# A change to a kernel

A Trainium2 kernel in raw Bass. Each change is traced through the code before it is run; then its result is given, and at the end why.

## The inputs

From the reference program:

~~~python
kernel_name = 'mk_cond_seq_d2_seqx_r4_13ce27'
~~~

The reference program's inputs, by name, type and shape:

~~~text
x: float32 [16, 256, 256]
cond_1024: float32 [16, 256]
mask_BxSxSx11_ik0: int32 [16, 256, 256, 11]
L0_cond_W_self: float32 [256, 512]
L0_cond_b_self: float32 [256]
L0_cond_w_bias: float32 [11]
L0_cond_b_bias: float32 []
L0_cond_Wq: float32 [2, 256, 256]
L0_cond_bq: float32 [2, 256]
L0_cond_Wk: float32 [2, 256, 256]
L0_cond_bk: float32 [2, 256]
L0_cond_Wout: float32 [2, 16, 16, 256]
L0_cond_bout: float32 [2, 256]
L1_cond_mat_qkv_w: float32 [768, 256]
L1_cond_q_bias: float32 [256]
L1_cond_v_bias: float32 [256]
L1_cond_scale_mul: float32 [1, 16, 1, 1]
L1_cond_proj_w: float32 [256, 256]
L1_cond_proj_b: float32 [256]
L1_cond_ada_w: float32 [1536, 256]
L1_cond_ada_b: float32 [1536]
L1_cond_fc1_w: float32 [1024, 256]
L1_cond_fc1_b: float32 [1024]
L1_cond_fc2_w: float32 [256, 1024]
L1_cond_fc2_b: float32 [256]
~~~

## The kernel

This version passes the check below. Parts that the changes do not touch are left out, as marked.

~~~python
from contextlib import ExitStack
import concourse.bass as bass
from concourse import mybir
from concourse.alu_op_type import AluOpType as ALU
F32 = mybir.dt.float32
BF16 = mybir.dt.bfloat16
F32R = mybir.dt.float32r
I32 = mybir.dt.int32
ACT = mybir.ActivationFunctionType
AX_X = mybir.AxisListType.X
P = 128
B, N, F = 16, 256, 256
T = N // P
C2 = F // P
H, HD = 16, 16
HT = P // HD
M, L = 20, 11
# ... lines 18 to 31 left out
def ge(eng, sem, value):
    if not isinstance(value, int) or value > 0:
        eng.wait_ge(sem, value)
# ... lines 35 to 44 left out
def loads(b, par):
    return (b - par) * 8 + 16
def following(f):
    return None if f is None or (isinstance(f, int) and f == B - 1) else f + 1
def build(nc, t):
    with ExitStack() as top:
        def alloc(scope, name, shape, dt=F32):
            return scope.enter_context(nc.sbuf_tensor(name, shape, dt))
        def sems(scope, *names):
            return [scope.enter_context(nc.semaphore(n)) for n in names]
        ps = top.enter_context(nc.psum_tensor("ps", [P, 8, 512], F32))
        x_res = alloc(top, "x_res", [P, B * T, F])
        ident = alloc(top, "ident", [P, P])
        ident_b = alloc(top, "ident_b", [P, P], BF16)
        ones = alloc(top, "ones", [P, P])
        neg_half = alloc(top, "neg_half", [P, 2 * T])
        ln_eps = alloc(top, "ln_eps", [P, 2 * T])
        zero = alloc(top, "zero", [P, 1])
        head_of_row = alloc(top, "head_of_row", [P, HT])
        w_qkv = alloc(top, "w_qkv", [P, C2, 3 * F])
        w_proj = alloc(top, "w_proj", [P, C2, F])
        with ExitStack() as loaded:
            w_fc1 = alloc(loaded, "w_fc1", [P, C2, DFF])
            w_fc2 = alloc(loaded, "w_fc2", [P, DFF // P, F])
        w1_low = alloc(top, "w1_low", [P, C2 * DFF], F32R)
        w2_low = alloc(top, "w2_low", [P, DFF * C2], F32R)
        ada = alloc(top, "ada", [P, 6 * C2, B])
        bias_qk = alloc(top, "bias_qk", [P, 2 * F])
        b_v = alloc(top, "b_v", [P, C2])
        b_proj = alloc(top, "b_proj", [P, C2])
        b_fc1 = alloc(top, "b_fc1", [P, DFF // P])
# ... lines 76 to 82 stand in the diff
        mean_var = alloc(early, "mean_var", [P, T, 2])
        var_eps = alloc(early, "var_eps", [P, T])
        rstd = alloc(early, "rstd", [P, T])
        x_hat = alloc(early, "x_hat", [P, T, F])
        x1T = alloc(early, "x1T", [P, 2, C2, N])
        qk = alloc(early, "qk", [P, T, 2 * F])
        squares = alloc(early, "squares", [P, T, 2 * F])
# ... lines 90 to 97 left out
        w_ada = alloc(early, "w_ada", [P, C2, 6 * F])
        parts = w_ada[:].rearrange("p k n -> p (k n)").bitcast(BF16).rearrange("p (a w s n) -> p a w s n", a=2, w=2, s=3)
        ones_b = alloc(early, "ones_b", [P, H * N * 2 // P], BF16)
        ada_in, = sems(top, "ada_in")
        xT_in, adj_in = (sems(top, f"{n}_even", f"{n}_odd") for n in ("xT_in", "adj_in"))
        with ExitStack() as graph:
            w_x = alloc(graph, "w_x", [P, C2, F])
            w_q = alloc(graph, "w_q", [P, 2, C2, F])
            b_self = alloc(graph, "b_self", [P, C2])
            b_q = alloc(graph, "b_q", [P, 2, C2])
            b_out = alloc(graph, "b_out", [P, 2, C2])
            b_out_sum = alloc(graph, "b_out_sum", [P, C2])
            w_label = alloc(graph, "w_label", [P, L])
            b_label = alloc(graph, "b_label", [P, 1])
            q_cond = alloc(graph, "q_cond", [P, C2, B])
            k_all = alloc(graph, "k_all", [P, 2 * C2, B * M])
# ... lines 114 to 119 stand in the diff
                w_c = alloc(setup, "w_c", [P, C2, F])
                w_k = alloc(setup, "w_k", [P, 2, C2, F])
                w_o = alloc(setup, "w_o", [P, 2, C2, F])
                b_k = alloc(setup, "b_k", [P, 2, C2])
                condT = alloc(setup, "condT", [P, C2, B])
# ... lines 125 to 131 left out
                (consts_set, first_in, kv_in, small_in, exp_made, sig_made, silu_made, cond_mm,
                 cond_out, sum20_mm, nz_made, cond20_made, feat20_mm, feat20_made, kv_mm, kv_out,
                 chain, clamped, place_clamped, place_exp) = sems(
                    setup, "consts_set", "first_in", "kv_in", "small_in", "exp_made", "sig_made",
                    "silu_made", "cond_mm", "cond_out", "sum20_mm", "nz_made", "cond20_made",
# ... lines 137 to 140 left out
                def _(sp):
                    sp.dma_start(condT[:], t["condT"].rearrange("(k p) b -> p k b", p=P)).then_inc(first_in, 16)
                    sp.dma_start(w_c[:], t["w_selfT"][F:2 * F, :].rearrange("(k p) n -> p k n", p=P)).then_inc(first_in, 16)
                    sp.dma_start(w_x[:], t["w_selfT"][0:F, :].rearrange("(k p) n -> p k n", p=P)).then_inc(first_in, 16)
                    for k in range(C2):
                        sp.dma_start(x20[:, k, :].rearrange("p (b m) -> p b m", m=M),
                                     t["xT"][k * P:(k + 1) * P, :].rearrange("p (b n) -> p b n", b=B)[:, :, 0:M]
# ... lines 148 to 152 left out
                    sp.dma_start(xT[:, 0], t["xT"][:, 0:N].rearrange("(k p) n -> p k n", p=P)).then_inc(xT_in[0], 16)
                    sp.dma_start(adj[:, 0].rearrange("p (t e) -> p t e", t=T),
                                 t["adj"][0:N, :].rearrange("(t p) e -> p t e", p=P)).then_inc(adj_in[0], 16)
                    for dst, src in ((w_qkv, t["w_qkvT"]), (w_proj, t["w_projT"]), (w_fc1, t["w_fc1T"]),
                                     (w_fc2, t["w_fc2T"])):
                        sp.dma_start(dst[:], src.rearrange("(k p) n -> p k n", p=P)).then_inc(late_weights, 16)
                    for dst, src in ((b_v, t["b_v"]), (b_proj, t["b_proj"]), (b_fc1, t["b_fc1"]), (b_fc2, t["b_fc2"])):
                        sp.dma_start(dst[:], src).then_inc(late_weights, 16)
                    sp.wait_ge(kv_in, 48)
                    sp.wait_ge(small_in, 13 * 16)
                @block.gpsimd
                def _(pool):
                    nc.gpsimd.memset(ident[:], 0.0).then_inc(chain, 1)
# ... lines 166 to 171 stand in the diff
                    nc.gpsimd.memset(three_halves[:], 1.5).then_inc(chain, 1)
                    pool.wait_ge(chain, 4)
                    nc.gpsimd.affine_select(out=ident[:], in_=ident[:], compare_op=ALU.not_equal, fill=1.0, base=0,
                                            pattern=[[-1, P]], channel_multiplier=1).then_inc(consts_set, 1)
# ... lines 176 to 181 left out
                    nc.gpsimd.tensor_copy(ident_b[:], ident[:]).then_inc(consts_set, 1)
                    nc.gpsimd.tensor_scalar(row_head[:], head_of_row[:], 1.0 / 3.0, 0.0, ALU.mult, ALU.add).then_inc(consts_set, 1)
                @block.scalar
                def _(act):
                    for dst, src in ((b_self, t["b_self"]), (b_ada, t["b_ada"])):
# ... lines 187 to 192 left out
                    act.dma_start(bias_qk[:, 0:F], t["b_qkv_q"].partition_broadcast(P)).then_inc(small_in, 16)
                    for e in range(2):
                        for i in range(2):
                            act.dma_start(place_offset[e::2, i:i + 1], t["scale_mul"][8 * e + 4 * i:8 * e + 4 * i + 4].unsqueeze(1)
# ... lines 197 to 204 left out
                    for c in range(2 * C2):
                        act.wait_ge(kv_mm, 2 * c + 1)
                        nc.scalar.activation(k_all[:, c, :], ps[:, 4, 0:B * M], ACT.Identity,
                                             bias=b_k[:, c // C2, c % C2:c % C2 + 1]).then_inc(kv_out, 1)
                        act.wait_ge(kv_mm, 2 * c + 2)
                        nc.scalar.activation(v_all[:, c, :], ps[:, 5, 0:B * M], ACT.Copy).then_inc(kv_out, 1)
                @block.vector
                def _(dve):
                    nc.vector.memset(bias_qk[:, F:2 * F], 0.0).then_inc(late_weights, 16)
                    dve.wait_ge(small_in, 13 * 16)
                    nc.vector.tensor_scalar(scale_in[:], scale_in[:], MAX_SCALE_MUL, None, ALU.min).then_inc(clamped, 1)
                    nc.vector.tensor_scalar(b_q[:], b_q[:], float(HD) ** -0.5, None, ALU.mult).then_inc(clamped, 1)
# ... lines 217 to 223 left out
                    nc.vector.tensor_tensor(silu[:], condT[:], sig[:], ALU.mult).then_inc(silu_made, 1)
# ... lines 225 to 227 left out
                    nc.vector.tensor_scalar(nz20[:], ps[:, 1, 0:B * M], 0.0, None, ALU.not_equal).then_inc(nz_made, 1)
                    dve.wait_ge(nz_made, 1)
                    dve.wait_ge(cond_out, 1)
                    for k in range(C2):
                        nc.vector.tensor_tensor(cond20[:, k, :].rearrange("p (b m) -> p b m", m=M),
                                                nz20[:].rearrange("p (b m) -> p b m", m=M),
                                                q_cond[:, k, :].unsqueeze(2).broadcast_to([P, B, M]), ALU.mult).then_inc(cond20_made, 1)
                    dve.wait_ge(cond20_made, C2)
                    dve.wait_ge(feat20_mm, 1)
                    for k in range(C2):
                        nc.vector.scalar_tensor_tensor(out=feat20[:, k, :], in0=ps[:, 2 + k, 0:B * M], scalar=b_self[:, k:k + 1],
                                                       in1=cond20[:, k, :], op0=ALU.add, op1=ALU.add).then_inc(feat20_made, 1)
                    dve.wait_ge(place_exp, 1)
                    nc.vector.tensor_scalar(place_offset[:], place_offset[:], -2.0 / 3.0, None, ALU.mult).then_inc(place_exp, 1)
                @block.tensor
                def _(pe):
# ... lines 244 to 250 left out
                    for k in range(C2):
                        mm = nc.tensor.matmul(ps[:, 1, 0:B * M], ones[:], x20[:, k, :], start=(k == 0), stop=(k == C2 - 1))
# ... lines 253 to 260 left out
                    for c in range(2 * C2):
                        d, f = c // C2, c % C2
                        for bank, w in ((4, w_k), (5, w_o)):
                            ge(pe, kv_out, 2 * c + bank - 5)
                            for k in range(C2):
                                mm = nc.tensor.matmul(ps[:, bank, 0:B * M], w[:, d, k, f * P:(f + 1) * P], feat20[:, k, :],
                                                      start=(k == 0), stop=(k == C2 - 1))
# ... lines 268 to 273 stand in the diff
                neg_half=neg_half, ln_eps=ln_eps, w_qkv=w_qkv, w_proj=w_proj, bias_qk=bias_qk, b_v=b_v, b_proj=b_proj,
                head_scale=head_scale, late_weights=late_weights, LATE=LATE, place_offset=place_offset, stats=stats,
                mean_var=mean_var, var_eps=var_eps, rstd=rstd, x_hat=x_hat, x1T=x1T, qk=qk, squares=squares, sum_sq=sum_sq,
                minus_half=minus_half, root=root, root_sq=root_sq, root_err=root_err, three_halves=three_halves,
                row_head=row_head, rest=rest, parts=parts)
        attention = top.enter_context(ExitStack())
        g.update(zero=zero, w_fc1=w_fc1, w_fc2=w_fc2, w1_low=w1_low, w2_low=w2_low, b_fc1=b_fc1, b_fc2=b_fc2)
        stages(nc, top, early, attention, t, alloc, sems, ps, g, graph_buffers)
def halves(ps, bank):
    return ps[:, bank, :].rearrange("p (a n) -> p a n", a=2)
def allocate_graph(alloc, scope):
    x_in = alloc(scope, "x_in", [P, 2, T, F])
    weighted = alloc(scope, "weighted", [P, E2 * L])
    count = alloc(scope, "count", [P, E2])
# ... lines 288 to 294 stand in the diff
    v_masked = alloc(scope, "v_masked", [P, 2 * C2, HT, M])
    v_blocks = alloc(scope, "v_blocks", [G4, 2, H // 2, 64])
    scores = alloc(scope, "scores", [P, 2, 2, T, H, M])
    row_max = alloc(scope, "row_max", [P, 2, T, H])
    total = alloc(scope, "row_sum", [P, 2, T, H])
# ... lines 300 to 306 stand in the diff
def norm_moments(nc, stats, mean_var, mv_made):
    for tt in range(T):
        nc.vector.bn_aggr(mean_var[:, tt, :], stats[:, tt, :]).then_inc(mv_made, 1)
def norm_root(pool, nc, b, mean_var, g, var_eps, rstd, mv_made, eps_made, rstd_made):
# ... lines 311 to 313 left out
    nc.gpsimd.tensor_tensor(rstd[:], var_eps[:], g["neg_half"][:, 0:T], ALU.pow).then_inc(rstd_made, 1)
def stages(nc, scope, early, attention, t, alloc, sems, ps, g, graph_buffers):
    x_res, ident, ones, head_of_row = g["x_res"], g["ident"], g["ones"], g["head_of_row"]
    w_x, w_q, b_self, b_q, b_out_sum = g["w_x"], g["w_q"], g["b_self"], g["b_q"], g["b_out_sum"]
# ... lines 318 to 325 stand in the diff
    stats, mean_var, var_eps, rstd, x_hat, x1T = g["stats"], g["mean_var"], g["var_eps"], g["rstd"], g["x_hat"], g["x1T"]
    qk, squares, sum_sq, minus_half, root = g["qk"], g["squares"], g["sum_sq"], g["minus_half"], g["root"]
# ... lines 328 to 337 stand in the diff
    KP = (N + 2) // 3
    parts_dram = nc.dram_tensor("parts_dram", (2, HT, 3, HD, C2 * N), BF16, kind="Internal").ap()
    key_sums = alloc(attention, "key_sums", [P, C2 * KP])
    key_blocks = alloc(attention, "key_blocks", [P, 2, C2, HT, KP], BF16)
# ... lines 342 to 349 left out
    o_tok = alloc(attention, "o_tok", [P, T, F])
# ... lines 351 to 375 left out
    x_hat_f = alloc(scope, "x_hat_f", [P, TT, F])
# ... lines 377 to 382 left out
    result = alloc(scope, "result", [P, 2, T * F])
# ... lines 384 to 388 left out
    w2_parts = [w[:].rearrange("p (k n) -> p k n", n=F) for w in (w2_high, w2_low)]
    (stats_made_f, mv_made_f, eps_made_f, rstd_made_f, xhat_made_f, xt_mm_f, x2_out, x2_high, x2_low, fc1_mm, gelu_made, h_high, h_low,
     fc2_first, fc2_mm, gated_dve, gated_act, back_mm, result_made, w1_split, w2_split, b2_made) = sems(
# ... lines 392 to 394 left out
    stored = sems(scope, "stored_even", "stored_odd")
    (stats_made, mv_made, eps_made, rstd_made, xhat_made, xt_mm, x1_out, qk_mm, qk_out, v_mm, v_out, sq_made, ss_made,
     root_step, qkn_made, qkt_mm, high_made, rest_made, mid_made, low_made, parts_out, low_out, stack_in, s_mm, max_made, m_mm, m_out,
     m_low_in, m_high_in, st_mm, exp_made, pv_mm, os_out, otok_mm, den_made, otok_made, ot_mm, ot_out, proj_mm, proj_out,
     res_mm, res_made, ones_set, key_ones_in, gated_bias, seeded, pairs_made, blocks_made) = sems(
# ... lines 400 to 412 left out
    def feat_at(b):
        return x_res[:, bass.ds(b * T, T), :]
# ... lines 415 to 422 left out
    MAX_BANK = ROW_BANKS[1]
    def groups(b, s):
        return () if b is None else GROUPS_AT[s]
    def group_of(n):
# ... lines 427 to 433 stand in the diff
                ge(sp, lab_w, f - 1)
                ge(sp, cnt_made, f - 1)
                sp.dma_start(adj[:, par].rearrange("p (t e) -> p t e", t=T),
                             t["adj"][bass.ds(f * N, N), :].rearrange("(t p) e -> p t e", p=P)).then_inc(adj_in[par], 16)
            if b is not None:
                ge(sp, x_made, b - 1)
                sp.dma_start(x_in[:, 1 - par], t["x"][bass.ds(b * N, N), :].rearrange("(t p) f -> p t f", p=P)
                             ).then_inc(x_arrived[1 - par], 16)
        turns(graph_turn, sp, 3)
        def max_row(b, par, i):
            sp.wait_ge(m_out, 2 * b + i + 1)
# ... lines 445 to 477 left out
        sp.dma_start(x_in[:, 1], t["x"][(B - 1) * N:B * N, :].rearrange("(t p) f -> p t f", p=P)).then_inc(x_arrived[1], 16)
# ... lines 479 to 481 left out
        sp.dma_start(k_stack[KROWS:KROWS + 1].rearrange("o a h n -> o (a h n)").rearrange("o (p e) -> o p e", p=P),
                     ones_b[:]).then_inc(key_ones_in, 16)
        turns(turn, sp, 4, first=1, last=B + 2)
# ... lines 485 to 488 left out
        for par in range(2):
            sp.wait_ge(stored[par], 16 * (B // 2))
    @block.gpsimd
    def _(pool):
        own = head_of_row[:].unsqueeze(2).broadcast_to([P, HT, M])
        def shift(b, par, d):
            pool.wait_ge(edge_max, 2 * b + d + 1)
            nc.gpsimd.tensor_tensor(scores[:, par, d], scores[:, par, d], row_max[:, d].unsqueeze(3).broadcast_to([P, T, H, M]),
                                    ALU.subtract).then_inc(shifted, 1)
        def normalise(b, par, d):
            pool.wait_ge(rec_made, 2 * b + d + 1)
            nc.gpsimd.tensor_tensor(scores[:, par, d], scores[:, par, d], inverse[:, d].unsqueeze(3).broadcast_to([P, T, H, M]),
                                    ALU.mult).then_inc(norm_made, 1)
        def graph_turn(f, b, c, par):
            if b is not None:
                shift(b, 1 - par, 0)
            if f is not None:
                ge(pool, aff_mm, 2 * (f - 1))
                for k in range(2 * C2):
                    nc.gpsimd.tensor_tensor(k_blocks[:, par, k], k_all[:, k, bass.ds(f * M, M)].unsqueeze(1).broadcast_to([P, HT, M]),
                                            own, ALU.mult).then_inc(kb_made, 1)
            if b is not None:
                shift(b, 1 - par, 1)
            if f is not None:
                ge(pool, vt_mm, 2 * f)
                for k in range(2 * C2):
                    nc.gpsimd.tensor_tensor(v_masked[:, k], v_all[:, k, bass.ds(f * M, M)].unsqueeze(1).broadcast_to([P, HT, M]),
                                            own, ALU.mult).then_inc(vm_made, 1)
            if isinstance(f, int) and f in MOMENTS_AT:
# ... lines 518 to 525 left out
        def newton(f, n):
            old, new = root[(n + 1) % 2], root[n % 2]
            link(f, 4 * n + 1, nc.gpsimd.tensor_tensor(root_sq[:], old[:], old[:], ALU.mult))
            link(f, 4 * n + 2, nc.gpsimd.tensor_tensor(root_err[:], root_sq[:], minus_half[:], ALU.mult))
            link(f, 4 * n + 3, nc.gpsimd.tensor_tensor(root_sq[:], root_err[:], three_halves[:], ALU.add))
            link(f, 4 * n + 4, nc.gpsimd.tensor_tensor(new[:], root_sq[:], old[:], ALU.mult))
        def roots(f):
# ... lines 533 to 537 left out
            nc.gpsimd.tensor_tensor(by[:, :, 0, :], by[:, :, 0, :], head_scale[:].unsqueeze(1).broadcast_to([P, T, H]),
                                    ALU.mult).then_inc(root_step, 1)
# ... lines 540 to 542 left out
        def blocks_of_pairs(f, par):
# ... lines 544 to 554 left out
            for k in range(C2):
                nc.gpsimd.tensor_tensor(key_blocks[:, par, k], key_sums[:, k * KP:(k + 1) * KP].unsqueeze(1).broadcast_to([P, HT, KP]),
                                        row_head[:].unsqueeze(2).broadcast_to([P, HT, KP]), ALU.mult).then_inc(blocks_made, 1)
        def turn(f, b, c, d, par):
            ahead = following(f)
            if ahead is not None:
                norm_root(pool, nc, ahead, mean_var, g, var_eps, rstd, mv_made, eps_made, rstd_made)
            if f is not None:
                if not isinstance(f, int) or f >= ROOTS_ON_VECTOR:
# ... lines 564 to 567 left out
            if isinstance(c, int) and c == B - 2:
                pool.wait_ge(g["late_weights"], g["LATE"])
                split(w_fc1, w1_high, w1_low, w1_split)
                ffn_root(0)
            if isinstance(c, int) and c == B - 1:
# ... lines 573 to 609 left out
    def _(act):
        def exponentials(b, par, d):
            act.wait_ge(shifted, 2 * b + d + 1)
            nc.scalar.activation(scores[:, par, d], scores[:, par, d], ACT.Exp).then_inc(weight_exp, 1)
        def take_queries(f, par, d):
            act.wait_ge(q_mm, 2 * f + d + 1)
            for k in range(C2):
                nc.scalar.activation(qT[:, par, d, k, :], halves(ps, 2 + d)[:, k, :], ACT.Identity,
                                     bias=b_q[:, d, k:k + 1], scale=float(HD) ** -0.5).then_inc(q_out, 1)
        def take_weights(c, d):
            act.wait_ge(wT_mm, 2 * c + d + 1)
            ge(act, mix_mm, c)
            nc.scalar.activation(weightT[:, d], ps[0:G4, 6:8, :].rearrange("p t (c n) -> p t c n", c=4),
                                 ACT.Copy).then_inc(wT_out, 1)
        def take_values(b, par):
            act.wait_ge(vt_mm, 2 * b + 2)
# ... lines 626 to 641 stand in the diff
                exponentials(b, 1 - par, 0)
                take_values(b, 1 - par)
                exponentials(b, 1 - par, 1)
            if f is not None:
# ... lines 646 to 648 left out
        def shift_scale(n, par, bank=SIDE):
            act.wait_ge(xt_mm, n + 1)
            ge(act, v_mm, n - 1)
            for k in range(C2):
                nc.scalar.activation(x1T[:, par, k, :], halves(ps, bank)[:, k, :], ACT.Identity,
                                     bias=ada[:, 4 * C2 + k, bass.ds(n, 1)],
                                     scale=ada[:, 2 * C2 + k, bass.ds(n, 1)]).then_inc(x1_out, 1)
# ... lines 656 to 659 left out
        def take_v(b, par):
            act.wait_ge(v_mm, b + 1)
            ge(act, pv_mm, 4 * (b - 1))
            if isinstance(b, int):
                act.wait_ge(ones_set, 1)
            nc.scalar.activation(v_ones[:, par, :, :, 0:HD], halves(ps, SIDE).rearrange("p t (h d) -> p t h d", d=HD),
                                 ACT.Copy).then_inc(v_out, 1)
        def take_maxima(b, i):
            act.wait_ge(m_mm, 2 * b + i + 1)
            ge(act, m_row_in[i], 16 * b)
            nc.scalar.activation(neg_maxT[:, i, :], ps[0:HT, MAX_BANK, 0:N // 2].bitcast(BF16), ACT.Identity,
                                 bias=place_offset[:, i:i + 1]).then_inc(m_out, 1)
# ... lines 672 to 676 left out
        def take_sums(c, i):
            act.wait_ge(pv_mm, 4 * c + 2 * i + 2)
            ge(act, otok_mm, c)
            nc.scalar.activation(o_sumsT[:, i, :], ps[:, PV_BANK, :], ACT.Copy).then_inc(os_out, 1)
        def add_bias_v(d):
            act.wait_ge(ot_mm, d + 1)
            ge(act, proj_mm, d)
            for k in range(C2):
                nc.scalar.activation(oT[:, k, :], halves(ps, SIDE)[:, k, :], ACT.Identity, bias=b_v[:, k:k + 1]).then_inc(ot_out, 1)
        def gate(d):
            act.wait_ge(proj_mm, d + 1)
            ge(act, res_mm, d)
            if isinstance(d, int):
                ge(act, gated_bias, C2)
            for k in range(C2):
                nc.scalar.activation(projT[:, k, :], halves(ps, SIDE)[:, k, :], ACT.Identity, bias=b_gated[:, k, bass.ds(d, 1)],
                                     scale=ada[:, k, bass.ds(d, 1)]).then_inc(proj_out, 1)
        def high(f, par):
            ge(act, parts_out, 4 * 16 * (f - 1))
            ge(act, s_mm, GROUPS * (f - 1))
            for w in range(2):
                act.wait_ge(qkt_mm, 2 * f + w + 1)
                nc.scalar.activation(parts[:, par, w, 0, :], ps[:, QK_BANK + 1 - w, :], ACT.Copy).then_inc(high_made, 1)
        def mid(f, par):
            for w in range(2):
                act.wait_ge(rest_made, 2 * f + w + 1)
                nc.scalar.activation(parts[:, par, w, 1, :], rest[:, w, :], ACT.Copy).then_inc(mid_made, 1)
        def turn(f, b, c, d, par):
            for s in range(SLOTS):
# ... lines 706 to 709 left out
                if following(f) is not None and s == 4:
                    shift_scale(following(f), 1 - par)
                if isinstance(c, int) and c == B - 1 and s == 0:
# ... lines 713 to 716 left out
                if isinstance(c, int) and c == B - 1 and s < C2:
                    ffn_scale(0, (s,))
                if c is not None and s == 0 and not (isinstance(c, int) and c == B - 1):
# ... lines 720 to 734 left out
        def ffn_scale(n, channels=range(C2)):
            act.wait_ge(xt_mm_f, n + 1)
            ge(act, x2_low, C2 * n)
            for k in channels:
                for h in range(2):
                    b = 2 * n + h
                    nc.scalar.activation(half(x2T[:, k, :], h), half(ps[:, xt_bank(n, k), :], h), ACT.Identity,
                                         bias=ada[:, 5 * C2 + k, b:b + 1], scale=ada[:, 3 * C2 + k, b:b + 1]).then_inc(x2_out, 1)
        def ffn_gate(n):
# ... lines 744 to 747 left out
            for h in range(2):
                b = 2 * n + h
                nc.scalar.activation(half(outT[:, 1, :], h), half(ps[:, FC2_BANK + 1, :], h), ACT.Identity,
                                     bias=b2_gated[:, b:b + 1], scale=ada[:, C2 + 1, b:b + 1]).then_inc(gated_act, 1)
# ... lines 752 to 766 left out
        for s in range(STEPS):
# ... lines 768 to 770 left out
            nc.scalar.activation(hidden[:, s % RAW, :], ps[:, FC1[s % FC1_BANKS], :], ACT.Gelu, bias=b_fc1[:, m:m + 1]).then_inc(gelu_made, 1)
            act.wait_ge(gelu_made, s + 1)
            ge(act, fc2_mm, s - H_SLOTS + 1)
            nc.scalar.activation(hidden_parts[0][:, s % H_SLOTS, :], hidden[:, s % RAW, :], ACT.Copy).then_inc(h_high, 1)
# ... lines 775 to 784 left out
    def _(dve):
        def moments(n):
            dve.wait_ge(x_made, n + 1)
            norm_stats(nc, x_res, n, stats, stats_made)
            dve.wait_ge(stats_made, T * (n + 1))
            norm_moments(nc, stats, mean_var, mv_made)
        def normalise(n):
            dve.wait_ge(rstd_made, n + 1)
            ge(dve, xt_mm, n)
            for tt in range(T):
                nc.vector.tensor_scalar(x_hat[:, tt, :], x_res[:, bass.ds(n * T + tt, 1), :].rearrange("p a f -> p (a f)"),
                                        mean_var[:, tt, 0:1], rstd[:, tt:tt + 1], ALU.subtract, ALU.mult).then_inc(xhat_made, 1)
        def graph_scores(b, par, d):
# ... lines 798 to 800 left out
            for tt in range(T):
                nc.vector.tensor_tensor(
                    scores[:, par, d, tt], ps[:, 4 + tt, 0:H * M].rearrange("p (h m) -> p h m", m=M),
                    edge_bias[:, par, tt, d, :].unsqueeze(1).broadcast_to([P, H, M]), ALU.add).then_inc(aff_out, 1)
# ... lines 805 to 813 stand in the diff
            nc.vector.tensor_tensor(feat_at(f), halves(ps, 1), cond[:], ALU.add).then_inc(feat_out, 1)
        def label_products(f, par):
            dve.wait_ge(adj_in[par], loads(f, par))
            edges = adj[:, par].rearrange("p (e l) -> p e l", l=L)
            nc.vector.tensor_reduce(count[:], edges, AX_X, ALU.add).then_inc(cnt_made, 1)
            nc.vector.tensor_tensor(weighted[:].rearrange("p (e l) -> p e l", l=L), edges,
                                    w_label[:].unsqueeze(1).broadcast_to([P, E2, L]), ALU.mult).then_inc(lab_w, 1)
        def label_sums(f, par):
            dve.wait_ge(cnt_made, f + 1)
            nc.vector.tensor_scalar(no_edge[:], count[:], 0.0, NEG, ALU.is_le, ALU.mult).then_inc(neg_made, 1)
            dve.wait_ge(lab_w, f + 1)
            nc.vector.tensor_reduce(label_bias[:], weighted[:].rearrange("p (e l) -> p e l", l=L), AX_X,
                                    ALU.add).then_inc(lab_made, 1)
        def edge_biases(f, par):
            dve.wait_ge(neg_made, f + 1)
            dve.wait_ge(lab_made, f + 1)
            nc.vector.scalar_tensor_tensor(out=edge_bias[:, par].rearrange("p t d m -> p (t d m)"), in0=label_bias[:],
                                           scalar=b_label[:, 0:1], in1=no_edge[:], op0=ALU.add, op1=ALU.add).then_inc(edge_made, 1)
        def sums(b, par, d):
            dve.wait_ge(weight_exp, 2 * b + d + 1)
            nc.vector.tensor_reduce(total[:, d], scores[:, par, d], AX_X, ALU.add).then_inc(sum_made, 1)
            dve.wait_ge(sum_made, 2 * b + d + 1)
            nc.vector.reciprocal(inverse[:, d], total[:, d]).then_inc(rec_made, 1)
        def take_output(c):
            dve.wait_ge(mix_mm, c + 1)
            ge(dve, out_mm, c)
            for k in range(C2):
                nc.vector.scalar_tensor_tensor(out=mixT[:, k, :], in0=halves(ps, 1)[:, k, :], scalar=b_out_sum[:, k:k + 1],
                                               in1=feat_at(c)[:, k, :], op0=ALU.add, op1=ALU.add).then_inc(mixT_made, 1)
        def graph_residual(c, par):
            dve.wait_ge(out_mm, c + 1)
            dve.wait_ge(x_arrived[par], loads(c, par))
            dve.wait_ge(mixT_made, C2 * (c + 1))
            nc.vector.scalar_tensor_tensor(
                out=x_res[:, bass.ds(c * T, T), :].rearrange("p t f -> p (t f)"), in0=ps[:, 0, :], scalar=0.0,
                in1=x_in[:, par].rearrange("p t f -> p (t f)"), op0=ALU.max, op1=ALU.add).then_inc(x_made, 1)
        def take_ada(i):
            dve.wait_ge(ada_mm, i + 1)
            for j in range(3 * C2 * i, 3 * C2 * (i + 1)):
                scaled = 2 * C2 <= j < 4 * C2
# ... lines 854 to 861 stand in the diff
            if f is not None:
                label_products(f, par)
            if b is not None:
                graph_scores(b, 1 - par, 1)
            if isinstance(f, int) and f in MOMENTS_AT:
# ... lines 867 to 870 left out
                sums(b, 1 - par, 0)
            if f is not None:
                label_sums(f, par)
            if b is not None:
# ... lines 875 to 880 stand in the diff
                normalise(0)
            if isinstance(f, int) and f in ADA_AT:
                take_ada(ADA_AT.index(f))
        turns(graph_turn, dve, 3)
# ... lines 885 to 892 left out
        def first_guess(f):
# ... lines 894 to 897 left out
            nc.vector.tensor_scalar(minus_half[:], sum_sq[:], -0.5, None, ALU.mult).then_inc(seeded, 1)
# ... lines 899 to 901 left out
            nc.vector.tensor_scalar(root[1][:].bitcast(I32), root[0][:].bitcast(I32), -1.0, SEED, ALU.mult, ALU.add).then_inc(seeded, 1)
        def newton(f, n):
# ... lines 904 to 906 left out
            nc.vector.tensor_tensor(root_sq[:], old[:], old[:], ALU.mult).then_inc(root_step, 1)
            dve.wait_ge(root_step, f * ROOT + 4 * n + 1)
            nc.vector.tensor_tensor(root_err[:], root_sq[:], minus_half[:], ALU.mult).then_inc(root_step, 1)
            dve.wait_ge(root_step, f * ROOT + 4 * n + 2)
            nc.vector.scalar_tensor_tensor(out=new[:], in0=root_err[:], scalar=1.5, in1=old[:], op0=ALU.add, op1=ALU.mult
                                           ).then_inc(root_step, 2)
        def roots(f):
# ... lines 914 to 918 left out
            nc.vector.tensor_tensor(by[:, :, 0, :], by[:, :, 0, :], head_scale[:].unsqueeze(1).broadcast_to([P, T, H]),
                                    ALU.mult).then_inc(root_step, 1)
        def unit_qk(f):
            dve.wait_ge(root_step, 13 * (f + 1))
            ge(dve, qkt_mm, 2 * f)
            nc.vector.tensor_tensor(qkn[:].rearrange("p t (h d) -> p (t h) d", d=HD), qk[:].rearrange("p t (h d) -> p (t h) d", d=HD),
                                    root[0][:].unsqueeze(2).broadcast_to([P, HH, HD]), ALU.mult).then_inc(qkn_made, 1)
# ... lines 926 to 938 left out
        def divide(d, bank=QK_BANK):
# ... lines 940 to 944 left out
            for tt in range(T):
                nc.vector.tensor_tensor(o_tok[:, tt, :].rearrange("p (c h d) -> p h c d", c=C2, d=HD),
                                        places[:, tt, :, 0:HD].rearrange("p (h c) d -> p h c d", c=C2),
                                        denom[:, tt, :].rearrange("p (h c) -> p h c", c=C2).unsqueeze(3).broadcast_to([P, HT, C2, HD]),
                                        ALU.mult).then_inc(otok_made, 1)
        def residual(d):
            dve.wait_ge(res_mm, d + 1)
            x = x_res[:, bass.ds(d * T, T), :].rearrange("p t f -> p (t f)")
            nc.vector.tensor_tensor(x, ps[:, SIDE, :], x, ALU.add).then_inc(res_made, 1)
        def turn(f, b, c, d, par):
            ahead = following(f)
            for s in range(SLOTS):
                for n in groups(b, s):
                    maxima(b, n)
                if ahead is not None and s == 0:
                    norm_stats(nc, x_res, ahead, stats, stats_made)
# ... lines 961 to 972 left out
                if isinstance(f, int) and f < ROOTS_ON_VECTOR and s == 2:
# ... lines 974 to 982 left out
                if isinstance(c, int) and c == B - 2:
# ... lines 984 to 986 left out
                    if s == 8:
                        dve.wait_ge(v_mm, B)
                        ffn_normalise(0)
                        nc.vector.tensor_scalar(b2_gated[:], ada[:, C2 + 1, :], b_fc2[:, 1:2], None, ALU.mult).then_inc(b2_made, 1)
                if isinstance(c, int) and c == B - 1 and s == 0:
# ... lines 992 to 995 left out
        def statistics(n):
            for tt in range(TT):
                nc.vector.bn_stats(stats_f[:, tt, :], x_res[:, n * TT + tt, :]).then_inc(stats_made_f, 1)
# ... lines 999 to 1002 left out
        def ffn_normalise(n):
            dve.wait_ge(rstd_made_f, n + 1)
            ge(dve, xt_mm_f, n)
            for tt in range(TT):
                nc.vector.tensor_scalar(x_hat_f[:, tt, :], x_res[:, n * TT + tt, :], mean_var_f[:, tt, 0:1], rstd_f[:, tt:tt + 1],
                                        ALU.subtract, ALU.mult).then_inc(xhat_made_f, 1)
# ... lines 1009 to 1018 left out
        def ffn_gate(n):
            dve.wait_ge(fc2_first, n + 1)
            ge(dve, back_mm, 2 * n)
            for h in range(2):
                b = 2 * n + h
                nc.vector.tensor_scalar(half(outT[:, 0, :], h), half(ps[:, FC2_BANK, :], h), b_fc2[:, 0:1], ada[:, C2, b:b + 1],
                                        ALU.add, ALU.mult).then_inc(gated_dve, 1)
        def add_residual(b):
            dve.wait_ge(back_mm, b + 1)
            ge(dve, stored[b % 2], 16 * (b // 2))
            nc.vector.tensor_tensor(result[:, b % 2, :], ps[:, OUT_BANK, :], x_res[:, b * T:(b + 1) * T, :].rearrange("p t f -> p (t f)"),
# ... lines 1030 to 1043 left out
        dve.wait_ge(g["late_weights"], g["LATE"])
# ... lines 1045 to 1048 left out
        for k in range(C2):
            nc.vector.tensor_scalar(b_gated[:, k, :], ada[:, k, :], b_proj[:, k:k + 1], None, ALU.mult).then_inc(gated_bias, 1)
# ... lines 1051 to 1072 left out
        add_residual(B - 1)
    @block.tensor
    def _(pe):
        def raw_scores(b, par, d):
            pe.wait_ge(q_out, 4 * b + 2 * d + 2)
# ... lines 1078 to 1084 stand in the diff
            elif not isinstance(b, int) or b < B - 1:
                pe.wait_ge(vt_mm, 2 * b + 1)
            for tt in range(T):
                for k in range(C2):
# ... lines 1089 to 1101 stand in the diff
                    mm = nc.tensor.matmul(halves(ps, 1)[:, m, :], w_x[:, k, m * P:(m + 1) * P], xT[:, par, k, :],
                                          start=(k == 0), stop=(k == C2 - 1))
            mm.then_inc(feat_mm, 1)
        def queries(f, d):
            pe.wait_ge(feat_out, f + 1)
            ge(pe, q_out, 2 * C2 * f)
            for m in range(C2):
                for k in range(C2):
                    mm = nc.tensor.matmul(halves(ps, 2 + d)[:, m, :], w_q[:, d, k, m * P:(m + 1) * P], feat_at(f)[:, k, :],
                                          start=(k == 0), stop=(k == C2 - 1))
            mm.then_inc(q_mm, 1)
        def values_transposed(b, j):
            for k in range(2 * C2):
                o = (2 * k + j) * 64
                mm = nc.tensor.transpose(ps[0:G4, 0, o:o + 64],
                                         v_masked[64 * j:64 * j + 64, k, 4 * j:4 * j + 4].rearrange("p h m -> p (h m)"),
                                         ident[64 * j:64 * j + 64, 64 * j:64 * j + 64])
            mm.then_inc(vt_mm, 1)
# ... lines 1120 to 1127 left out
        def weights_of(c, par, d):
            if isinstance(c, int) and c == 0 and d == 0:
# ... lines 1130 to 1132 left out
            for tt in range(T):
                for k in range(4):
                    mm = nc.tensor.transpose(ps[0:G4, 6 + tt, k * P:(k + 1) * P],
                                             scores[:, par, d, tt, 4 * k:4 * k + 4].rearrange("p h m -> p (h m)"), ident[:])
            mm.then_inc(wT_mm, 1)
        def graph_channels(c, par, fronts):
            pe.wait_ge(wT_out, 2 * c + 2)
            pe.wait_ge(feat_out, fronts)
            pe.wait_ge(vb_made, c + 1)
            for m in range(C2):
                for d in range(2):
                    for j in range(2):
                        mm = nc.tensor.matmul(halves(ps, 1)[64 * j:64 * j + 64, m, :], v_blocks[:, par, 2 * (C2 * d + m) + j, :],
                                              weightT[:, d, :, 2 * m + j, :], start=(d == 0), stop=(d == 1))
            mm.then_inc(mix_mm, 1)
        def graph_tokens(c, backs):
            pe.wait_ge(mixT_made, C2 * (c + 1))
            pe.wait_ge(vb_made, backs)
            for tt in range(T):
                for k in range(C2):
                    mm = nc.tensor.transpose(ps[:, 0, (C2 * tt + k) * P:(C2 * tt + k + 1) * P], mixT[:, k, tt * P:(tt + 1) * P],
                                             ident[:])
# ... lines 1155 to 1161 stand in the diff
            if c is not None:
                weights_of(c, par, 0)
            if b is not None:
                raw_scores(b, 1 - par, 0)
# ... lines 1166 to 1180 left out
        def norm_transposed(n, bank=SIDE):
            pe.wait_ge(xhat_made, T * (n + 1))
            ge(pe, v_out, n - 1)
            for tt in range(T):
                for k in range(C2):
                    mm = nc.tensor.transpose(halves(ps, bank)[:, k, tt * P:(tt + 1) * P], x_hat[:, tt, k * P:(k + 1) * P], ident[:])
            mm.then_inc(xt_mm, 1)
        def make_qk(f, par, tt):
# ... lines 1189 to 1191 left out
            for k in range(C2):
                mm = nc.tensor.matmul(ps[:, QK_BANK + tt, :], x1T[:, par, k, tt * P:(tt + 1) * P], w_qkv[:, k, 0:2 * F],
                                      start=(k == 0), stop=(k == C2 - 1))
            mm.then_inc(qk_mm, 1)
        def make_v(b, par):
            ge(pe, res_made, b - 2)
            for tt in range(T):
                for k in range(C2):
                    mm = nc.tensor.matmul(halves(ps, SIDE)[:, tt, :], x1T[:, par, k, tt * P:(tt + 1) * P], w_qkv[:, k, 2 * F:3 * F],
                                          start=(k == 0), stop=(k == C2 - 1))
            mm.then_inc(v_mm, 1)
        def row_scores(b, par, n):
# ... lines 1204 to 1207 left out
            if n == 1:
                ge(pe, m_out, 2 * b)
                if isinstance(b, int) and b == 0:
# ... lines 1211 to 1215 left out
        def max_transposed(b, i):
            pe.wait_ge(max_made, GROUPS * b + 4 * (i + 1))
            for tt in range(T):
                mm = nc.tensor.transpose(ps[0:HT, MAX_BANK, tt * P // 2:(tt + 1) * P // 2].bitcast(BF16),
                                         neg_max[:, tt, HT * i:HT * (i + 1)], ident_b[:])
            mm.then_inc(m_mm, 1)
        def split_qk(f, d):
# ... lines 1223 to 1225 left out
            for w in range(2):
                for tt in range(T):
                    for k in range(C2):
                        mm = nc.tensor.transpose(halves(ps, QK_BANK + 1 - w)[:, k, tt * P:(tt + 1) * P],
                                                 qkn[:, tt, w * F + k * P:w * F + (k + 1) * P], ident[:])
                mm.then_inc(qkt_mm, 1)
        def col_scores(c, par, s):
            if isinstance(c, int) and c == 0 and s == 0:
# ... lines 1234 to 1246 left out
        def values(c, par, hg):
            if isinstance(c, int) and c == 0 and hg == 0:
# ... lines 1249 to 1252 left out
            for kt in range(T):
                for j in range(4):
                    place = 4 * hg + j
                    mm = nc.tensor.matmul(halves(ps, PV_BANK)[32 * j:32 * j + 32, hg % 2, :],
# ... lines 1257 to 1274 left out
        def output_channels(d, f):
            pe.wait_ge(otok_made, T * (d + 1))
            pe.wait_ge(v_out, min(d + 3, B) if isinstance(d, int) else d + 3)
            if following(f) is not None:
# ... lines 1279 to 1386 left out
        pe.wait_ge(q_out, 2 * C2 * B)
# ... lines 1388 to 1391 left out
        pe.wait_ge(g["late_weights"], g["LATE"])
# ... lines 1393 to 1395 left out
        pe.wait_ge(vt_mm, 2 * B - 1)
# ... lines 1397 to 1400 left out
        pe.wait_ge(aff_out, 2 * T * B)
# ... lines 1402 to 1464 left out
~~~

## The check

Each version is built for the chip and then run in the instruction-level simulator with its race detector on. The run must end, and the outputs must be finite and agree with the reference within bounds. A version can fail by a data race, a semaphore race, a deadlock, NaN or inf, wrong values, a read of memory that it has not written, or a refusal by the build. The simulator fills memory that was never written with NaN and refuses most reads of bytes that still belong to an earlier tile.

## Change 1, to the kernel above

~~~diff
--- before.py
+++ after.py
@@ -76,7 +76,7 @@
         b_fc2 = alloc(top, "b_fc2", [P, C2])
         head_scale = alloc(top, "head_scale", [P, H])
         place_offset = alloc(top, "place_offset", [HT, 2])
-        late_weights, = sems(top, "late_weights")
+        ones_sq_set, late_weights = sems(top, "ones_sq_set", "late_weights")
         LATE = 9 * 16
         early = top.enter_context(ExitStack())
         stats = alloc(early, "stats", [P, T, 6])
@@ -114,6 +114,7 @@
             v_all = alloc(graph, "v_all", [P, 2 * C2, B * M])
             b_ada = alloc(graph, "b_ada", [P, 6 * C2])
             silu = alloc(graph, "silu", [P, C2, B])
+            ones_sq = alloc(graph, "ones_sq", [P, P], BF16)
             xT = alloc(graph, "xT", [P, 2, C2, N])
             adj = alloc(graph, "adj", [P, 2, T * 2 * M * L], I32)
             with ExitStack() as setup:
@@ -166,6 +167,7 @@
                     nc.gpsimd.memset(head_of_row[:], 1.0).then_inc(chain, 1)
                     nc.gpsimd.memset(ones[:], 1.0).then_inc(consts_set, 1)
                     nc.gpsimd.memset(neg_half[:], -0.5).then_inc(consts_set, 1)
+                    nc.gpsimd.memset(ones_sq[:], 1.0).then_inc(ones_sq_set, 1)
                     nc.gpsimd.memset(ln_eps[:], LN_EPS).then_inc(consts_set, 1)
                     nc.gpsimd.memset(zero[:], 0.0).then_inc(consts_set, 1)
                     nc.gpsimd.memset(ones_b[:], 1.0).then_inc(chain, 1)
@@ -268,6 +270,7 @@
                             mm.then_inc(kv_mm, 1)
             graph_buffers = allocate_graph(alloc, graph)
             g = dict(
+                ones_sq=ones_sq, ones_sq_set=ones_sq_set,
                 x_res=x_res, ident=ident, ones=ones, head_of_row=head_of_row, w_x=w_x, w_q=w_q, b_self=b_self, b_q=b_q,
                 b_out_sum=b_out_sum, w_label=w_label, b_label=b_label, q_cond=q_cond, k_all=k_all, v_all=v_all, xT=xT, adj=adj, ada=ada,
                 w_ada=w_ada, b_ada=b_ada, silu=silu, ada_in=ada_in, xT_in=xT_in, adj_in=adj_in, ident_b=ident_b, ones_b=ones_b,
@@ -288,7 +291,9 @@
     no_edge = alloc(scope, "no_edge", [P, E2])
     label_bias = alloc(scope, "label_bias", [P, E2])
     edge_bias = alloc(scope, "edge_bias", [P, 2, T, 2, M])
-    nz = alloc(scope, "nz", [P, N])
+    row_total = alloc(scope, "row_total", [P, T])
+    summed = alloc(scope, "summed", [P, F], BF16)
+    nz_diag = alloc(scope, "nz_diag", [P, T, P], BF16)
     cond = alloc(scope, "cond", [P, C2, N])
     qT = alloc(scope, "qT", [P, 2, 2, C2, N])
     k_blocks = alloc(scope, "k_blocks", [P, 2, 2 * C2, HT, M])
@@ -300,7 +305,7 @@
     inverse = alloc(scope, "row_inverse", [P, 2, T, H])
     weightT = alloc(scope, "weightT", [G4, 2, T, 4, P])
     mixT = alloc(scope, "mixT", [P, C2, N])
-    return (x_in, weighted, count, no_edge, label_bias, edge_bias, nz, cond, qT, k_blocks, v_masked, v_blocks, scores, row_max, total, inverse, weightT, mixT)
+    return (x_in, weighted, count, no_edge, label_bias, edge_bias, row_total, summed, nz_diag, cond, qT, k_blocks, v_masked, v_blocks, scores, row_max, total, inverse, weightT, mixT)
 def norm_stats(nc, x_res, b, stats, stats_made):
     for tt in range(T):
         nc.vector.bn_stats(stats[:, tt, :], x_res[:, bass.ds(b * T + tt, 1), :].rearrange("p a f -> p (a f)")).then_inc(stats_made, 1)
@@ -318,8 +323,8 @@
     w_label, b_label, q_cond, k_all, v_all = g["w_label"], g["b_label"], g["q_cond"], g["k_all"], g["v_all"]
     xT, adj, xT_in, adj_in = g["xT"], g["adj"], g["xT_in"], g["adj_in"]
     ada, w_ada, b_ada, silu, ada_in = g["ada"], g["w_ada"], g["b_ada"], g["silu"], g["ada_in"]
-    (x_in, weighted, count, no_edge, label_bias, edge_bias, nz, cond, qT, k_blocks, v_masked, v_blocks, scores, row_max, total, inverse, weightT, mixT) = graph_buffers
-    ident_b, ones_b = g["ident_b"], g["ones_b"]
+    (x_in, weighted, count, no_edge, label_bias, edge_bias, row_total, summed, nz_diag, cond, qT, k_blocks, v_masked, v_blocks, scores, row_max, total, inverse, weightT, mixT) = graph_buffers
+    ident_b, ones_b, ones_sq = g["ident_b"], g["ones_b"], g["ones_sq"]
     w_qkv, w_proj, bias_qk = g["w_qkv"], g["w_proj"], g["bias_qk"]
     b_v, b_proj, head_scale = g["b_v"], g["b_proj"], g["head_scale"]
     place_offset, row_head, rest, parts = g["place_offset"], g["row_head"], g["rest"], g["parts"]
@@ -328,10 +333,11 @@
     root_sq, root_err, three_halves = g["root_sq"], g["root_err"], g["three_halves"]
     qkn = squares
     x_arrived = sems(scope, "x_in_arrived_even", "x_in_arrived_odd")
-    (sums_mm, nz_made, cond_made, feat_mm, feat_out, q_mm, q_out, kb_made, vm_made, vt_mm,
+    x_tokens_in = sems(scope, "x_tokens_even", "x_tokens_odd")
+    (totals_made, diag_made, nz_mm, cond_made, feat_mm, feat_out, q_mm, q_out, kb_made, vm_made, vt_mm,
      vb_made, cnt_made, lab_w, lab_made, neg_made, edge_made, aff_mm, aff_out, edge_max, shifted, weight_exp,
      sum_made, rec_made, norm_made, wT_mm, wT_out, mix_mm, mixT_made, out_mm, x_made, ada_mm, ada_out) = sems(
-        scope, "sums_mm", "nz_made_g", "cond_made", "feat_mm", "feat_out", "q_mm", "q_out",
+        scope, "totals_made", "diag_made", "nz_mm", "cond_made", "feat_mm", "feat_out", "q_mm", "q_out",
         "kb_made", "vm_made", "vt_mm", "vb_made", "cnt_made", "lab_w", "lab_made", "neg_made", "edge_made",
         "aff_mm", "aff_out", "edge_max", "shifted", "weight_exp", "sum_made", "rec_made", "norm_made", "wT_mm", "wT_out",
         "mix_mm", "mixT_made", "out_mm", "x_made", "ada_mm", "ada_out")
@@ -427,7 +433,12 @@
         return n // 4, n // 2 % 2, n % 2
     @block.sync
     def _(sp):
+        def x_tokens(f, par):
+            sp.dma_start(x_res[:, bass.ds(f * T, T), :], t["x"][bass.ds(f * N, N), :].rearrange("(t p) f -> p t f", p=P)
+                         ).then_inc(x_tokens_in[par], 16)
         def graph_turn(f, b, c, par):
+            if f is not None:
+                x_tokens(f, par)
             if f is not None and not (isinstance(f, int) and f == 0):
                 ge(sp, feat_mm, f - 1)
                 sp.dma_start(xT[:, par], t["xT"][:, bass.ds(f * N, N)].rearrange("(k p) n -> p k n", p=P)).then_inc(xT_in[par], 16)
@@ -626,16 +637,26 @@
             ge(act, mix_mm, b - 1)
             nc.scalar.activation(v_blocks[:, par], ps[0:G4, 0, :].rearrange("p (c v) -> p c v", v=64),
                                  ACT.Copy).then_inc(vb_made, 1)
+        def row_totals(n, par):
+            act.wait_ge(x_tokens_in[par], loads(n, par))
+            ge(act, diag_made, n)
+            for tt in range(T):
+                nc.scalar.activation(summed[:], x_res[:, bass.ds(n * T + tt, 1), :].rearrange("p a f -> p (a f)"), ACT.Copy,
+                                     accum_out=row_total[:, tt:tt + 1]).then_inc(totals_made, 1)
         def graph_turn(f, b, c, par):
-            if f is not None:
-                act.wait_ge(nz_made, f + 1)
+            if isinstance(f, int) and f == 0:
+                row_totals(0, 0)
+            if f is not None:
+                act.wait_ge(nz_mm, f + 1)
                 ge(act, feat_out, f)
                 for k in range(C2):
-                    nc.scalar.activation(cond[:, k, :], nz[:], ACT.Identity, bias=b_self[:, k:k + 1],
+                    nc.scalar.activation(cond[:, k, :], halves(ps, 4)[:, 0, :], ACT.Identity, bias=b_self[:, k:k + 1],
                                          scale=q_cond[:, k, bass.ds(f, 1)]).then_inc(cond_made, 1)
             if c is not None:
                 take_weights(c, 0)
                 take_weights(c, 1)
+            if following(f) is not None:
+                row_totals(following(f), 1 - par)
             if f is not None:
                 take_queries(f, par, 0)
             if b is not None:
@@ -805,9 +826,11 @@
             dve.wait_ge(aff_out, T * (2 * b + d + 1))
             nc.vector.tensor_reduce(row_max[:, d], scores[:, par, d], AX_X, ALU.max).then_inc(edge_max, 1)
         def nonzero(f):
-            dve.wait_ge(sums_mm, f + 1)
-            ge(dve, cond_made, C2 * f)
-            nc.vector.tensor_scalar(nz[:], halves(ps, 4)[:, 0, :], 0.0, None, ALU.not_equal).then_inc(nz_made, 1)
+            dve.wait_ge(totals_made, T * (f + 1))
+            ge(dve, nz_mm, f)
+            nc.vector.scalar_tensor_tensor(out=nz_diag[:], in0=row_total[:].unsqueeze(2).broadcast_to([P, T, P]), scalar=0.0,
+                                           in1=ident_b[:].unsqueeze(1).broadcast_to([P, T, P]), op0=ALU.not_equal, op1=ALU.mult
+                                           ).then_inc(diag_made, 1)
         def features(f):
             dve.wait_ge(feat_mm, f + 1)
             dve.wait_ge(cond_made, C2 * (f + 1))
@@ -854,8 +877,9 @@
                 nc.vector.tensor_scalar(ada[:, j, :], ps[:, 6 + i, j * B:(j + 1) * B], b_ada[:, j:j + 1],
                                         1.0 if scaled else 0.0, ALU.add, ALU.add).then_inc(ada_out, 1)
         def graph_turn(f, b, c, par):
-            if f is not None:
-                nonzero(f)
+            if isinstance(f, int) and f == 0:
+                nonzero(0)
+            if f is not None:
                 features(f)
             if b is not None:
                 graph_scores(b, 1 - par, 0)
@@ -875,6 +899,8 @@
                 sums(b, 1 - par, 1)
             if f is not None:
                 edge_biases(f, par)
+            if following(f) is not None:
+                nonzero(following(f))
             if c is not None:
                 graph_residual(c, par)
             if isinstance(f, int) and f == MOMENTS_AT[0]:
@@ -1078,7 +1104,7 @@
             pe.wait_ge(kb_made, 2 * C2 * (b + 1))
             ge(pe, aff_out, T * (2 * b + d))
             if d == 0:
-                pe.wait_ge(nz_made, B if following(b) is None else b + 2)
+                pe.wait_ge(cond_made, C2 * (B if following(b) is None else b + 2))
                 pe.wait_ge(vm_made, 2 * C2 * (b + 1))
                 if not isinstance(b, int) or b < B - 1:
                     ge(pe, x_made, b - 1)
@@ -1089,13 +1115,16 @@
                     mm = nc.tensor.matmul(ps[:, 4 + tt, k * HT * M:(k + 1) * HT * M], qT[:, par, d, k, tt * P:(tt + 1) * P],
                                           k_blocks[:, par, C2 * d + k].rearrange("p h m -> p (h m)"), start=True, stop=True)
             mm.then_inc(aff_mm, 1)
-        def row_sums(f, par):
+        def nonzero_rows(f):
+            pe.wait_ge(diag_made, f + 1)
+            ge(pe, aff_out, 2 * T * (f - 1))
+            if isinstance(f, int) and f == 0:
+                pe.wait_ge(g["ones_sq_set"], 1)
+            for tt in range(T):
+                mm = nc.tensor.matmul(halves(ps, 4)[:, 0, tt * P:(tt + 1) * P], ones_sq[:], nz_diag[:, tt, :], start=True, stop=True)
+            mm.then_inc(nz_mm, 1)
+        def features(f, par):
             pe.wait_ge(xT_in[par], loads(f, par))
-            ge(pe, aff_out, 2 * T * (f - 1))
-            for k in range(C2):
-                mm = nc.tensor.matmul(halves(ps, 4)[:, 0, :], ones[:], xT[:, par, k, :], start=(k == 0), stop=(k == C2 - 1))
-            mm.then_inc(sums_mm, 1)
-        def features(f, par):
             ge(pe, mixT_made, C2 * (f - 2))
             for m in range(C2):
                 for k in range(C2):
@@ -1155,7 +1184,7 @@
             mm.then_inc(out_mm, 1)
         def graph_turn(f, b, c, par):
             if f is not None:
-                row_sums(f, par)
+                nonzero_rows(f)
                 features(f, par)
             if isinstance(f, int) and f in ADA_AT:
                 modulations(ADA_AT.index(f))
~~~

### Trace

Step 1. Hunks in order.
- `ones_sq_set` joins `late_weights`.
- `ones_sq` [P,P] BF16 enters the graph scope; gpsimd sets it to 1.0 and increments `ones_sq_set`; it goes into `g`.
- `nz` (1024 B per partition) is replaced by `row_total` (8 B), `summed` (512 B) and `nz_diag` (512 B); the return and unpack lists follow.
- Semaphores `x_tokens_in[2]`, `totals_made`, `diag_made`, `nz_mm` arrive; `sums_mm` and the graph's `nz_made` go.
- SP: `x_tokens(f, par)` loads token rows into x_res slot f at the head of each turn.
- ACT: `row_totals` sums rows; `cond` now reads PSUM bank 4 after `nz_mm`.
- DVE: `nonzero` builds `nz_diag`, one turn ahead.
- PE: `raw_scores` waits on `cond_made`; `nonzero_rows` replaces `row_sums`; `features` takes over the xT wait.

Step 2. Constants and space. `ones_sq` is filled once. PE does `pe.wait_ge(g["ones_sq_set"], 1)` at f=0, before its first read. The new memset increments neither `chain` nor `consts_set`, so `pool.wait_ge(chain, 4)` keeps its count. Growth is 8+512+512+256-1024 = 264 B per partition before any padding, which is small. `ident_b` is written in the setup block. The setup-to-stages boundary is not printed in full, but existing graph code reads `ident` across it as well.

Step 3. Is the arithmetic the same? `row_total[:, tt]` holds the sum of token tt*128+p. `(row_total != 0) * ident_b` gives a diagonal of 0 or 1, exact in BF16. `ones_sq.T @ nz_diag` puts diagonal entry j in column j on all partitions, in columns tt*128 to tt*128+127. That is the layout `nz` had. The accumulator adds fp32 results, by the Trainium skill's page on ScalarE activation tables, so the BF16 `summed` output does not feed the sum. Both matmuls have `start=True` in bank 4 on disjoint columns. The second clears bits, not data, and nothing accumulates later, so the values stay.

Step 4. Operands. `nonzero` has two SBUF inputs starting at partition 0 and an immediate scalar. ACT reads PSUM fp32 and writes SBUF. The matmul takes BF16 on both sides. No operand rule is broken here.

Step 5. Bank 4. Can `nonzero_rows(1)` overwrite what `cond(0)` still reads? PE waits `diag_made >= 2`. DVE runs `nonzero(1)` after `features(0)`, which waits `cond_made >= 2`, so the ACT reads are over. At f=7, `ge(pe, aff_out, 2*T*6)` = 24 covers graph_scores 0 to 5. `raw_scores(6,0)` waits `cond_made >= 2*8` = 16, covering cond(7). For b=15, `following` is None and the wait is 32, the final total. The removed `nz_made` waits are replaced by these.

Step 6. Small buffers. `row_total` rewritten for n: `ge(act, diag_made, n)` means nonzero(n-1) has read it. `nz_diag` rewritten for f: `ge(dve, nz_mm, f)` means the matmuls of f-1 are done. `summed` is written twice on ACT's FIFO queue and never read. `cond` is guarded by `ge(act, feat_out, f)`.

Step 7. x_res slot f. `features(f)` writes it after `cond_made >= C2*(f+1)`, which follows nz_mm, diag_made and `totals_made >= T*(f+1)`. The features thus overwrite the tokens only after ACT has read them, provided ACT's own wait really certifies the load.

Step 8. Deadlock? Turn 0: SP issues tokens 0; ACT totals 0; DVE nonzero(0); PE nonzero_rows(0); ACT cond(0). ACT then needs tokens 1, issued at the head of SP turn 1, and SP turn 0 has no printed wait. In turn i, ACT needs tokens i+1; SP turn i waits for feat_mm and lab_w at i-1 and x_made at i-2, all reached by the end of turn i-1. No cycle is visible. For the last f=15, `following` gives None and the look-ahead stops on ACT and DVE alike.

Step 9. Does each `x_tokens_in` wait have one possible set of increments? ACT waits `loads(0,0)` = 16, `loads(1,1)` = 16, `loads(2,0)` = 32. SP by hand, with b=f-1:
- turn 0: tokens 0 to sem even. The xT and adj loads are skipped, b is None, no wait.
- turn 1: tokens 1 to sem odd; `ge(sp, feat_mm, 0)`, `ge(sp, lab_w, 0)`, `ge(sp, cnt_made, 0)` and `ge(sp, x_made, -1)` all emit nothing, since `ge` waits only for values above 0.
- turn 2: tokens 2 to sem even, at the head of the turn, ahead of `ge(sp, feat_mm, 1)`.

So tokens 0 and tokens 2 can be in flight together on `x_tokens_in[0]`, while ACT waits for 16. Their destination slots differ, but the semaphore is the same.

Step 10. Does queue order save it? The Trainium skill's DMA page says completion is not FIFO per issuing engine, and that two DMAs in flight sharing one semaphore let a wait pass before the earlier one has fully landed. Some of the 16 increments can come from tokens 2. ACT could then read slot 0 early. Nothing printed makes SP wait for `totals_made` or `x_tokens_in[0]` first.

Step 11. Odd parity: tokens 3 go at the head of turn 3. SP turn 2 has waited feat_mm >= 1, lab_w >= 1, cnt_made >= 1 and x_made >= 0 (nothing). feat_mm 1 implies totals of batch 0 only, and label_products(0) precedes nonzero(1) on DVE. Tokens 1 may still be in flight, so the same overlap exists.

Step 12. Later turns. Before tokens 4, SP turn 3 waited x_made >= 1, that is graph_residual(0) in DVE turn 2. It stands after nonzero(3), which needs row_totals(3) and so all earlier token loads. For tokens 9, turn 8 waits x_made >= 6, from DVE turn 7 after nonzero(8). The steady state is ordered; only the first turns are open. By contrast, xT(2) waits feat_mm >= 1 and adj(2) waits lab_w >= 1. The body of `turns` is left out, so a hidden barrier there cannot be excluded, but no printed line shows one.

Step 13. Ranking. The one fault found is the unguarded reuse of `x_tokens_in[par]` at turns 2 and 3, where ACT's wait for 16 can be met by increments of two loads. The early read of x_res would be its consequence, so the semaphore race is met first. Values, banks, space and deadlock look sound. The forecast is a semaphore race; the main doubt is whether the detector regards the two loads on one queue as ordered.

Verdict before the run: it fails with a semaphore race (chance of passing: 24 in 100).

### Result

The version failed with a semaphore race.

~~~text
SemaphoreRace: Activation (I-1445) waits for semaphore $129 x_tokens_even >= 16, which can be met by SP (I-217) (incremented it to 16) and also by SP (I-222) (incremented it to 32): on hardware the wait may pass after either.
~~~

## Trying a fix

Steps 9 and 10 found this. Activation I-1445 is the ACT wait `loads(0, 0)` = 16; SP I-217 and I-222 are tokens 0 and tokens 2 on `x_tokens_even`, reaching 16 and 32. Before reuse, `x_tokens` must wait for `totals_made` of batch f-2, which covers step 11's odd twin.

~~~diff
--- before.py
+++ after.py
@@ -435,4 +435,5 @@
     def _(sp):
         def x_tokens(f, par):
+            ge(sp, totals_made, T * (f - 1))
             sp.dma_start(x_res[:, bass.ds(f * T, T), :], t["x"][bass.ds(f * N, N), :].rearrange("(t p) f -> p t f", p=P)
                          ).then_inc(x_tokens_in[par], 16)
~~~

Tokens 2 now wait for `totals_made` 2 and tokens 3 for 4, so each increment follows the ACT wait of the previous load on its semaphore. ACT makes the totals of f-2 in turn f-3, or in turn 0 for batch 0, so SP adds no cycle. The main risks are faults hidden behind the first: the back-to-back writes of `summed`, the accumulator output, or an overlap in left-out lines. Chance of passing: 80 in 100.

The patched version failed with a data race.

~~~text
RaceCondition: Single-core race (core 0)
WRITE(summed) without proper synchronization with prior op WRITE(summed) which is Activation instruction #25, but this WRITE is only synchronized with Activation instructions through #24.
Prior Instruction I-1453 : ACT Activation wait:S[x_tokens_even]>=16 out=[dt.bfloat16@summed_set:[[256, 128], [1, 256]], dt.float32@row_total_set:[[2, 128], [1, 1]]] in=[dt.float32@x_res_set:[[8192, 128], [1, 256]], 0, 1, 0] func=ActivationFunctionType.Copy  update:S[totals_made]++1
Current Instruction I-1454 : ACT Activation out=[dt.bfloat16@summed_set:[[256, 128], [1, 256]], dt.float32@row_total_set+1:[[2, 128], [1, 1]]] in=[dt.float32@x_res_set+256:[[8192, 128], [1, 256]], 0, 1, 0] func=ActivationFunctionType.Copy  update:S[totals_made]++1
~~~

### A second try, on top of the first

The first try's fault is gone: I-1453 passes its wait for `x_tokens_even` >= 16, and a fault that it hid now shows. I-1453 and I-1454 are the two activations of `row_totals` for batch 0. Their `row_total` columns differ, +0 and +1, but both write all of `summed[:]`. ACT #25 is the first write, and the second is synchronized only through #24, because no wait stands inside the `tt` loop. Change 1's `summed` allocation and its use as the output of both activations set this off. Step 6 relied on ACT's FIFO queue. Across batches `diag_made` already orders the writes, since DVE first waits for both totals. The repair has to supply a completion wait between the two: `totals_made` >= `T * n + tt`. A second slot would also do, but it costs 512 B.

~~~diff
--- before.py
+++ after.py
@@ -643,4 +643,5 @@
             ge(act, diag_made, n)
             for tt in range(T):
+                ge(act, totals_made, T * n + tt)
                 nc.scalar.activation(summed[:], x_res[:, bass.ds(n * T + tt, 1), :].rearrange("p a f -> p (a f)"), ACT.Copy,
                                      accum_out=row_total[:, tt:tt + 1]).then_inc(totals_made, 1)
~~~

For batch n, `T * n` totals exist before `tt` = 0 and `T * n + 1` before `tt` = 1, so each wait is met by an earlier ACT activation and cannot deadlock. The second write of `summed` now follows the completion of the first. No space is added. `nz_diag` and `row_total` are guarded by `nz_mm` and `diag_made`. What remains is a fault in later turns, or in left-out lines, that neither run has reached. Chance of passing: 84 in 100.

The patched version passed the check.

The run confirms both waits together: no race is reported and the run ends; the patched version was not run on a chip. It cures the semaphore race. The second wait meets the checker's rule only: `summed` is never read, so it changes no output. What the patch gives up is the overlap of tokens f with tokens f-2, and of the two activations in `row_totals`. At `tt` = 0 the new wait adds nothing, since `diag_made` already implies it. The odd-parity case was never named by a message.

## Why change 1 failed

The rule for the first fault: where all increments are DMA loads of 16, as here, an increment that a wait did not count is safe only when it is ordered after that wait, or after the increments that the wait counted. Issue order on SP gives neither. The Trainium skill's DMA page states the same hazard for the chip, so there ACT could sum stale `x_res` rows, or late tokens could overwrite features (not run).

Before the change no tokens were loaded for the sums: PE summed `xT`, whose load waits for `feat_mm` >= f-1, after PE's own wait for batch f-2.

The rule for the second fault: the checker wants a completion wait or an explicit drain between two ACT writes of the same SBUF bytes, although one engine issues both. ACT's queue order does not count as that wait. This does not extend to matmuls of one row tile: those of one accumulation group write the same PSUM bytes with no wait between them, and they pass. The old `nz` had one writer per batch, on DVE, behind `cond_made`. Nothing reads `summed`, so no wrong value on a chip follows from this overlap by the printed lines.

The trace in hindsight. The forecast was right. Steps 9 and 10 decided it and hold. The result settles the doubt in step 13: the detector does not treat the increments of these two loads, issued by one engine with no wait between them, as ordered. It also shows that nothing in the left-out body of `turns`, an open point in step 12, ordered this pair. The odd-parity overlap of step 11 is closed in the patched version by `totals_made` >= 4 at f=3. Step 6 let the two writes of `summed` pass on ACT's FIFO queue; the first try's run shows that the checker refuses them, and the patched version puts a wait between them.

To carry over. When a prefetch DMA alternates between two semaphores by parity, run the first turns by hand and find the emitted wait that puts load f behind the consumer's wait for load f-2, or behind the completion of load f-2 itself. Separate destination slots do not protect a shared semaphore. Under this check, an SBUF scratch output of ACT that nothing reads still needs a completion wait or an explicit drain between its writes, or a slot for each.
